# Graph convolution and adjacency-weighted attention with normalisations over sixteen graphs

A Trainium2 kernel in raw Bass, and a series of changes to it. Each change is traced through the code, then its result is given.

The kernel pipelines sixteen graphs of 512 nodes and 256 features: turn g computes the attention of graph g, runs the convolution of graph g + 1 and finishes the output normalisation of graph g - 1. `each_turn` writes out three turns at each end and runs graphs 2 to 13 in a loop, two per trip. Operands of the main products are split into a high and a low f32r part by the scalar, vector and GPSIMD engines, and the tensor engine sums three products per pair in PSUM. `xin`, `adj` and `yout` have two slots by graph parity, while `u`, `var2`, `rstd2` and `shift2` have one copy that every graph reuses. All order between engines comes from counting semaphores, awaited mostly through `reach` and `reach_dma` with thresholds computed from the graph number.

## The inputs

The reference program's inputs, by name, type and shape:

~~~text
x: float32 [16, 512, 256]
adj: float32 [16, 512, 512]
L0_gnn_kernel: float32 [256, 256]
L1_gnn_Wq_w: float32 [256, 256]
L1_gnn_Wq_b: float32 [256]
L1_gnn_Wk_w: float32 [256, 256]
L1_gnn_Wk_b: float32 [256]
L1_gnn_Wv_w: float32 [256, 256]
L1_gnn_Wv_b: float32 [256]
~~~

## The kernel

This version passes the check below.

~~~python
import concourse.bass as bass
from concourse import mybir
from contextlib import ExitStack
P = 128
GRAPHS = 16
NODES = 512
FEATURES = 256
BLOCKS = NODES // P
CHUNKS = FEATURES // P
HALF = NODES // 2
VCOLS = FEATURES + 2
BANK = 512
EPS = 1e-5
def build(nc, x, adj_t, w0, wq_bq, wk, wv_t, bq_rep, bk_col, bv_rep, identity, out):
    f32, f32r = mybir.dt.float32, mybir.dt.float32r
    ALU, ACT, AX = mybir.AluOpType, mybir.ActivationFunctionType, mybir.AxisListType
    with ExitStack() as ctx:
        def sbuf(name, shape, dtype=f32):
            return ctx.enter_context(nc.sbuf_tensor(name, shape, dtype))
        def sem(name):
            return ctx.enter_context(nc.semaphore(name))
        adj = sbuf("adj", [P, 2, BLOCKS, NODES])
        xin = sbuf("xin", [P, 2, BLOCKS, FEATURES])
        adj_h = sbuf("adj_h", [P, BLOCKS, NODES], f32r)
        adj_l = sbuf("adj_l", [P, BLOCKS, NODES], f32r)
        x_h = sbuf("x_h", [P, BLOCKS, FEATURES], f32r)
        x_l = sbuf("x_l", [P, BLOCKS, FEATURES], f32r)
        t_h = sbuf("t_h", [P, 2, CHUNKS, HALF], f32r)
        t_l = sbuf("t_l", [P, 2, CHUNKS, HALF], f32r)
        r = sbuf("r", [P, BLOCKS, FEATURES])
        x1 = sbuf("x1", [P, BLOCKS, FEATURES])
        x1b = sbuf("x1b", [P, BLOCKS, FEATURES])
        x1t_h = sbuf("x1t_h", [P, CHUNKS, NODES], f32r)
        x1t_l = sbuf("x1t_l", [P, CHUNKS, NODES], f32r)
        y_h = sbuf("y_h", [P, CHUNKS, NODES], f32r)
        y_l = sbuf("y_l", [P, CHUNKS, NODES], f32r)
        v_h = sbuf("v_h", [P, BLOCKS, VCOLS], f32r)
        v_l = sbuf("v_l", [P, BLOCKS, VCOLS], f32r)
        c_key = sbuf("c_key", [P, BLOCKS])
        expo = sbuf("expo", [P, BLOCKS, NODES])
        wgt = sbuf("wgt", [P, BLOCKS, NODES])
        wgt_h = sbuf("wgt_h", [P, BLOCKS, NODES], f32r)
        wgt_l = sbuf("wgt_l", [P, BLOCKS, NODES], f32r)
        u = sbuf("u", [P, BLOCKS, FEATURES])
        yout = sbuf("yout", [P, 2, BLOCKS, FEATURES])
        xmax = sbuf("xmax", [P, BLOCKS])
        mask = sbuf("mask", [P, BLOCKS])
        neg_half = sbuf("neg_half", [P, BLOCKS])
        stats1 = sbuf("stats1", [P, BLOCKS, 6])
        mv1 = sbuf("mv1", [P, BLOCKS, 2])
        var1 = sbuf("var1", [P, BLOCKS])
        rstd1 = sbuf("rstd1", [P, BLOCKS])
        mrstd1 = sbuf("mrstd1", [P, BLOCKS])
        shift1 = sbuf("shift1", [P, BLOCKS])
        rsum = sbuf("rsum", [P, BLOCKS])
        stats2 = sbuf("stats2", [P, BLOCKS, 6])
        mv2 = sbuf("mv2", [P, BLOCKS, 2])
        var2 = sbuf("var2", [P, BLOCKS])
        rstd2 = sbuf("rstd2", [P, BLOCKS])
        shift2 = sbuf("shift2", [P, BLOCKS])
        ident = sbuf("ident", [P, P])
        w0_f = sbuf("w0_f", [P, CHUNKS, FEATURES])
        w0_h = sbuf("w0_h", [P, CHUNKS, FEATURES], f32r)
        w0_l = sbuf("w0_l", [P, CHUNKS, FEATURES], f32r)
        wq_f = sbuf("wq_f", [P, CHUNKS, VCOLS])
        wk_f = sbuf("wk_f", [P, CHUNKS, FEATURES])
        wv_f = sbuf("wv_f", [P, CHUNKS, VCOLS])
        wv_h = sbuf("wv_h", [P, CHUNKS, VCOLS], f32r)
        wv_l = sbuf("wv_l", [P, CHUNKS, VCOLS], f32r)
        wqk_h = sbuf("wqk_h", [P, CHUNKS, FEATURES], f32r)
        wqk_l = sbuf("wqk_l", [P, CHUNKS, FEATURES], f32r)
        bqr = sbuf("bqr", [P, CHUNKS, P])
        bkc = sbuf("bkc", [P, CHUNKS])
        bv = sbuf("bv", [P, FEATURES])
        y_bias = sbuf("y_bias", [P, CHUNKS])
        bqbk = sbuf("bqbk", [P, 1])
        psum = ctx.enter_context(nc.psum_tensor("psum", [P, 8, BANK], f32))
        Y_BANK = [0, 1]
        V_BANK = 2
        S_BANK = [6, 7, 0, 1]
        T_BANK = [2, 3]
        O_BANK = [4, 5]
        X1T_BANK = [4, 5]
        Q_BANK = [6, 7, 3, 2]
        FOLD_BANK = [0, 1]
        BIAS_BANK = 6
        x_in = [sem("x_in0"), sem("x_in1")]
        adj_in = [sem("adj_in0"), sem("adj_in1")]
        adj0_in = [sem(f"adj0_in{k}") for k in range(BLOCKS)]
        stored = [sem("stored0"), sem("stored1")]
        last_stored = [sem("last_stored0"), sem("last_stored1")]
        w0_in, wk_in, wq_in, wv_in, bv_in, id_in = (
            sem(n) for n in ("w0_in", "wk_in", "wq_in", "wv_in", "bv_in", "id_in"))
        bk_in, bqr_in = sem("bk_in"), sem("bqr_in")
        const_set, w0h_out, w0l_out = sem("const_set"), sem("w0h_out"), sem("w0l_out")
        fold_mm, bias_mm, bias_out = sem("fold_mm"), sem("bias_mm"), sem("bias_out")
        wqkh_out, wqkl_out = sem("wqkh_out"), sem("wqkl_out")
        wvc_out, wvh_out, wvl_out = sem("wvc_out"), sem("wvh_out"), sem("wvl_out")
        xh_out, xl_out = sem("xh_out"), sem("xl_out")
        adjh_out, adjl_out = sem("adjh_out"), sem("adjl_out")
        t_mm, th_out, tl_out = sem("t_mm"), sem("th_out"), sem("tl_out")
        o_mm, r_out = sem("o_mm"), sem("r_out")
        mask_max, mask_out = sem("mask_max"), sem("mask_out")
        mv1_out, var1_out = sem("mv1_out"), sem("var1_out")
        rstd1_out, mrstd1_out = sem("rstd1_out"), sem("mrstd1_out")
        shift1_out, x1_out, x1_out_act = sem("shift1_out"), sem("x1_out"), sem("x1_out_act")
        x1b_out = sem("x1b_out")
        x1t_mm, x1th_out, x1tl_out = sem("x1t_mm"), sem("x1th_out"), sem("x1tl_out")
        y_mm, yh_out, yl_out = sem("y_mm"), sem("yh_out"), sem("yl_out")
        v_mm, vh_out, vl_out = sem("v_mm"), sem("vh_out"), sem("vl_out")
        c_out = sem("c_out")
        s_mm, exp_out = sem("s_mm"), sem("exp_out")
        wgt_out, wgth_out, wgtl_out = sem("wgt_out"), sem("wgth_out"), sem("wgtl_out")
        q_mm, rsum_out, u_out = sem("q_mm"), sem("rsum_out"), sem("u_out")
        mv2_out, var2_out, rstd2_out, shift2_out = sem("mv2_out"), sem("var2_out"), sem("rstd2_out"), sem("shift2_out")
        norm_out = sem("norm_out")
        def reach(engine, semaphore, i, m, each, nth):
            value = m * each + nth
            if isinstance(i, int):
                if i * each + value > 0:
                    engine.wait_ge(semaphore, i * each + value)
            else:
                engine.wait_ge(semaphore, i * each + value)
        def reach_dma(engine, by_parity, i, m, earlier=0):
            value = 16 * (m // 2 + 1 - earlier)
            if isinstance(i, int):
                if 8 * i + value > 0:
                    engine.wait_ge(by_parity[m % 2], 8 * i + value)
            else:
                engine.wait_ge(by_parity[m % 2], i * 8 + value)
        def exists(i, m):
            return not isinstance(i, int) or 0 <= i + m < GRAPHS
        def is_first(i, m):
            return isinstance(i, int) and i + m == 0
        def is_last(i, m):
            return isinstance(i, int) and i + m == GRAPHS - 1
        def each_turn(engine, turn):
            for b in range(-1, 2):
                turn(0, b)
            with engine.Fori(1, GRAPHS // 2 - 1) as pair:
                for m in range(2):
                    turn(pair * 2, m)
            for b in range(GRAPHS - 2, GRAPHS + 1):
                turn(0, b)
        def graph(dram, i, m):
            return dram[bass.ds(i + m, 1), :, :].rearrange("g p n -> (g p) n")
        def passes(high, low, moving_high, moving_low):
            return ((high, moving_high), (high, moving_low), (low, moving_high))
        def low_last(high, low, moving_high, moving_low):
            return ([(high, mv, c) for c in range(CHUNKS) for mv in (moving_high, moving_low)]
                    + [(low, moving_high, c) for c in range(CHUNKS)])
        block = ctx.enter_context(nc.Block())
        @block.sync
        def _(sp):
            def load_x(i, m):
                sp.dma_start(xin[:, m % 2].rearrange("p k f -> p (k f)"), graph(x, i, m)).then_inc(x_in[m % 2], 16)
            def store_pair(pair):
                cols = slice(2 * pair * FEATURES, 2 * (pair + 1) * FEATURES)
                sp.dma_start(out[GRAPHS - 1, :, cols],
                             yout[:, (GRAPHS - 1) % 2, 2 * pair:2 * pair + 2, :].rearrange("p k f -> p (k f)")
                             ).then_inc(last_stored[pair], 16)
            def load_adj(i, m):
                sp.dma_start(adj[:, m % 2].rearrange("p k n -> p (k n)"), graph(adj_t, i, m)).then_inc(adj_in[m % 2], 16)
            load_x(0, 0)
            for k in range(BLOCKS):
                sp.dma_start(adj[:, 0, k, :], adj_t[0, :, k * NODES:(k + 1) * NODES]).then_inc(adj0_in[k], 16)
            for tile, dram, loaded in ((w0_f, w0, w0_in), (wk_f, wk, wk_in), (wq_f, wq_bq, wq_in), (wv_f, wv_t, wv_in)):
                sp.dma_start(tile[:, :, :].rearrange("p k f -> p (k f)"), dram).then_inc(loaded, 16)
            sp.dma_start(ident[:, :], identity).then_inc(id_in, 16)
            sp.dma_start(bkc[:, :], bk_col).then_inc(bk_in, 16)
            sp.dma_start(bqr[:, :, :].rearrange("p k f -> p (k f)"), bq_rep).then_inc(bqr_in, 16)
            sp.dma_start(bv[:, :], bv_rep).then_inc(bv_in, 16)
            load_x(0, 1)
            load_adj(0, 1)
            def turn(i, m):
                if exists(i, m) and exists(i, m + 2):
                    reach(sp, r_out, i, m, 2, 2)
                    load_x(i, m + 2)
                if exists(i, m - 1):
                    if is_last(i, m - 1):
                        sp.wait_ge(norm_out, 2 * GRAPHS)
                        store_pair(1)
                    else:
                        reach(sp, norm_out, i, m - 1, 2, 2)
                        sp.dma_start(graph(out, i, m - 1), yout[:, (m - 1) % 2].rearrange("p k f -> p (k f)")
                                     ).then_inc(stored[(m - 1) % 2], 16)
                if exists(i, m) and exists(i, m + 2):
                    reach(sp, wgt_out, i, m, 4, 4)
                    load_adj(i, m + 2)
                if is_last(i, m):
                    sp.wait_ge(norm_out, 2 * GRAPHS - 1)
                    store_pair(0)
            each_turn(sp, turn)
            sp.wait_ge(stored[0], 16 * GRAPHS // 2)
            sp.wait_ge(stored[1], 16 * (GRAPHS // 2 - 1))
            for pair in range(2):
                sp.wait_ge(last_stored[pair], 16)
        @block.tensor
        def _(pe):
            def fold_weights():
                pe.wait_ge(wk_in, 16)
                pe.wait_ge(wq_in, 16)
                for c in range(CHUNKS):
                    for o in range(CHUNKS):
                        last = nc.tensor.matmul(psum[:, FOLD_BANK[c], 0:VCOLS], wk_f[:, o, c * P:(c + 1) * P],
                                                wq_f[:, o, :], start=(o == 0), stop=(o == CHUNKS - 1))
                last.then_inc(fold_mm, 1)
            def fold_biases():
                pe.wait_ge(bk_in, 16)
                pe.wait_ge(bqr_in, 16)
                for c in range(CHUNKS):
                    for o in range(CHUNKS):
                        nc.tensor.matmul(psum[:, BIAS_BANK, c:c + 1], wq_f[:, o, c * P:(c + 1) * P], bkc[:, o:o + 1],
                                         start=(o == 0), stop=(o == CHUNKS - 1))
                for o in range(CHUNKS):
                    last = nc.tensor.matmul(psum[:, BIAS_BANK, CHUNKS:CHUNKS + 1], bqr[:, o, :], bkc[:, o:o + 1],
                                            start=(o == 0), stop=(o == CHUNKS - 1))
                last.then_inc(bias_mm, 1)
            def make_y(i, m):
                order = ([(w, x1t_h, c) for c in range(CHUNKS) for w in (wqk_h, wqk_l)]
                         + [(wqk_h, x1t_l, c) for c in range(CHUNKS)])
                for fo in range(CHUNKS):
                    for n, (w, mv, c) in enumerate(order):
                        if fo == 0 and n % 2 == 0 and n < 2 * CHUNKS:
                            reach(pe, x1th_out, i, m, 2, c + 1)
                        if fo == 0 and n >= 2 * CHUNKS:
                            reach(pe, x1tl_out, i, m, 2, c + 1)
                        last = nc.tensor.matmul(psum[:, Y_BANK[fo], :], w[:, c, fo * P:(fo + 1) * P], mv[:, c, :],
                                                start=(n == 0), stop=(n == len(order) - 1))
                    last.then_inc(y_mm, 1)
            def make_v(i, m):
                reach(pe, u_out, i, m - 1, 4, 4)
                for k in range(BLOCKS):
                    rows = slice(k * P, (k + 1) * P)
                    for n, (st, mv, c) in enumerate(low_last(x1t_h, x1t_l, wv_h, wv_l)):
                        last = nc.tensor.matmul(psum[:, V_BANK + k, 0:VCOLS], st[:, c, rows], mv[:, c, :],
                                                start=(n == 0), stop=(n == 3 * CHUNKS - 1))
                    if k % 2:
                        last.then_inc(v_mm, 1)
            def make_scores(i, m):
                reach(pe, yh_out, i, m, 2, 2)
                reach(pe, yl_out, i, m, 2, 2)
                for k in range(BLOCKS):
                    rows = slice(k * P, (k + 1) * P)
                    for n, (st, mv, c) in enumerate(low_last(y_h, y_l, x1t_h, x1t_l)):
                        last = nc.tensor.matmul(psum[:, S_BANK[k], :], st[:, c, rows], mv[:, c, :],
                                                start=(n == 0), stop=(n == 3 * CHUNKS - 1))
                    last.then_inc(s_mm, 1)
            def make_t(i, m):
                reach(pe, xh_out, i, m, 1, 1)
                reach(pe, xl_out, i, m, 1, 1)
                reach(pe, vl_out, i, m - 1, 2, 2)
                for half in range(2):
                    nodes = slice(half * HALF, (half + 1) * HALF)
                    for f in range(CHUNKS):
                        cols = slice(f * P, (f + 1) * P)
                        for k in range(BLOCKS):
                            if half == 0 and f == 0:
                                reach(pe, adjh_out, i, m, 4, k + 1)
                                reach(pe, adjl_out, i, m, 4, k + 1)
                            for n, (st, mv) in enumerate(passes(x_h, x_l, adj_h, adj_l)):
                                last = nc.tensor.matmul(psum[:, T_BANK[half], f * HALF:(f + 1) * HALF],
                                                        st[:, k, cols], mv[:, k, nodes],
                                                        start=(k == 0 and n == 0), stop=(k == BLOCKS - 1 and n == 2))
                    last.then_inc(t_mm, 1)
            def make_o(i, m):
                for half in range(2):
                    reach(pe, th_out, i, m, 2, half + 1)
                    for k in range(2):
                        rows = slice(k * P, (k + 1) * P)
                        for n, (st, mv, c) in enumerate(low_last(t_h, t_l, w0_h, w0_l)):
                            if k == 0 and n == 2 * CHUNKS:
                                reach(pe, tl_out, i, m, 2, half + 1)
                            last = nc.tensor.matmul(psum[:, O_BANK[half], k * FEATURES:(k + 1) * FEATURES],
                                                    st[:, half, c, rows], mv[:, c, :],
                                                    start=(n == 0), stop=(n == 3 * CHUNKS - 1))
                    last.then_inc(o_mm, 1)
            def make_attention(i, m, q):
                if q == 0:
                    reach(pe, vh_out, i, m, 2, 2)
                    reach(pe, vl_out, i, m, 2, 2)
                rows = slice(q * P, (q + 1) * P)
                for k in range(BLOCKS):
                    if q == 0:
                        reach(pe, wgth_out, i, m, 4, k + 1)
                        reach(pe, wgtl_out, i, m, 4, k + 1)
                    for n, (st, mv) in enumerate(passes(wgt_h, wgt_l, v_h, v_l)):
                        last = nc.tensor.matmul(psum[:, Q_BANK[q], 0:VCOLS], st[:, k, rows], mv[:, k, :],
                                                start=(k == 0 and n == 0), stop=(k == BLOCKS - 1 and n == 2))
                last.then_inc(q_mm, 1)
            def make_x1t(i, m):
                for k in range(BLOCKS):
                    if k % 2 == 0:
                        reach(pe, x1_out, i, m, 2, k // 2 + 1)
                    else:
                        reach(pe, x1_out_act, i, m, 2, k // 2 + 1)
                    for c in range(CHUNKS):
                        last = nc.tensor.transpose(psum[:, X1T_BANK[c], k * P:(k + 1) * P],
                                                   x1[:, k, c * P:(c + 1) * P], ident[:, :])
                last.then_inc(x1t_mm, 1)
            def turn(i, m):
                if exists(i, m):
                    if is_first(i, m):
                        pe.wait_ge(wqkh_out, 1)
                        pe.wait_ge(wqkl_out, 1)
                    make_y(i, m)
                    if is_first(i, m):
                        pe.wait_ge(wvh_out, 1)
                        pe.wait_ge(wvl_out, 1)
                    make_v(i, m)
                    make_scores(i, m)
                if exists(i, m + 1):
                    make_t(i, m + 1)
                    if is_first(i, m + 1):
                        pe.wait_ge(w0h_out, 1)
                        pe.wait_ge(w0l_out, 1)
                    make_o(i, m + 1)
                    if is_first(i, m + 1):
                        fold_weights()
                if exists(i, m):
                    for q in range(3):
                        make_attention(i, m, q)
                if exists(i, m + 1):
                    if is_first(i, m + 1):
                        pe.wait_ge(id_in, 16)
                    make_x1t(i, m + 1)
                    if is_first(i, m + 1):
                        fold_biases()
                if exists(i, m):
                    make_attention(i, m, 3)
            each_turn(pe, turn)
        @block.scalar
        def _(act):
            flat = lambda t: t[:, :, :].rearrange("p a b -> p (a b)")
            nc.scalar.preload_act_table(ACT.Exp)
            def split_x(i, m):
                reach_dma(act, x_in, i, m)
                nc.scalar.activation(flat(x_h), xin[:, m % 2].rearrange("p k f -> p (k f)"), ACT.Copy).then_inc(xh_out, 1)
            def split_adj(i, m, k):
                if is_first(i, m):
                    act.wait_ge(adj0_in[k], 16)
                elif k == 0:
                    reach_dma(act, adj_in, i, m, earlier=(m + 1) % 2)
                nc.scalar.activation(adj_h[:, k, :], adj[:, m % 2, k, :], ACT.Copy).then_inc(adjh_out, 1)
            split_x(0, 0)
            def normalise(i, m, pair):
                reach(act, shift2_out, i, m, 2, pair + 1)
                if pair == 0:
                    reach_dma(act, stored, i, m - 2)
                for k in (2 * pair, 2 * pair + 1):
                    last = nc.scalar.activation(yout[:, m % 2, k, :], u[:, k, :], ACT.Identity,
                                                bias=shift2[:, k:k + 1], scale=rstd2[:, k:k + 1])
                last.then_inc(norm_out, 1)
            def turn(i, m):
                now, after = exists(i, m), exists(i, m + 1)
                if after:
                    split_adj(i, m + 1, 0)
                    split_adj(i, m + 1, 1)
                for fo in range(CHUNKS):
                    if now:
                        if is_first(i, m) and fo == 0:
                            act.wait_ge(bias_out, 1)
                        reach(act, y_mm, i, m, 2, fo + 1)
                        nc.scalar.activation(y_h[:, fo, :], psum[:, Y_BANK[fo], :], ACT.Identity,
                                             bias=y_bias[:, fo:fo + 1]).then_inc(yh_out, 1)
                    if after:
                        split_adj(i, m + 1, 2 + fo)
                if is_first(i, m + 1):
                    act.wait_ge(w0_in, 16)
                    nc.scalar.activation(flat(w0_h), flat(w0_f), ACT.Copy).then_inc(w0h_out, 1)
                if now:
                    for pair in range(2):
                        reach(act, v_mm, i, m, 2, pair + 1)
                        nc.scalar.activation(v_h[:, 2 * pair:2 * pair + 2, 0:FEATURES],
                                             psum[:, V_BANK + 2 * pair:V_BANK + 2 * pair + 2, 0:FEATURES],
                                             ACT.Copy).then_inc(vh_out, 1)
                if exists(i, m - 1) and not is_last(i, m):
                    if not is_last(i, m - 1):
                        normalise(i, m - 1, 0)
                    normalise(i, m - 1, 1)
                def split_weights(k):
                    reach(act, wgt_out, i, m, 4, k + 1)
                    nc.scalar.activation(wgt_h[:, k, :], wgt[:, k, :], ACT.Copy).then_inc(wgth_out, 1)
                if now:
                    reach(act, c_out, i, m, 1, 1)
                    for k in range(BLOCKS):
                        reach(act, s_mm, i, m, 4, k + 1)
                        nc.scalar.activation(expo[:, k, :], psum[:, S_BANK[k], :], ACT.Exp,
                                             bias=c_key[:, k:k + 1]).then_inc(exp_out, 1)
                        if k:
                            split_weights(k - 1)
                    split_weights(BLOCKS - 1)
                if after:
                    for half in range(2):
                        reach(act, t_mm, i, m + 1, 2, half + 1)
                        nc.scalar.activation(t_h[:, half].rearrange("p c n -> p (c n)"), psum[:, T_BANK[half], :],
                                             ACT.Copy).then_inc(th_out, 1)
                if exists(i, m + 2) and exists(i, m + 1):
                    split_x(i, m + 2)
                if after:
                    for half in range(2):
                        k = 2 * half + 1
                        reach(act, shift1_out, i, m + 1, 2, half + 1)
                        nc.scalar.activation(x1[:, k, :], r[:, k, :], ACT.Identity, bias=shift1[:, k:k + 1],
                                             scale=mrstd1[:, k:k + 1]).then_inc(x1_out_act, 1)
                if is_first(i, m + 1):
                    act.wait_ge(fold_mm, 1)
                    nc.scalar.activation(wqk_h[:, :, :], psum[:, 0:2, 0:FEATURES], ACT.Copy).then_inc(wqkh_out, 1)
                    act.wait_ge(wvc_out, 1)
                    nc.scalar.activation(flat(wv_h), flat(wv_f), ACT.Copy).then_inc(wvh_out, 1)
                if after:
                    reach(act, x1t_mm, i, m + 1, 1, 1)
                    for c in range(CHUNKS):
                        nc.scalar.activation(x1t_h[:, c, :], psum[:, X1T_BANK[c], :], ACT.Copy).then_inc(x1th_out, 1)
                if is_last(i, m):
                    normalise(i, m - 1, 0)
                    normalise(i, m - 1, 1)
                    normalise(i, m, 0)
            each_turn(act, turn)
        @block.vector
        def _(dve):
            flat = lambda t: t[:, :, :].rearrange("p a b -> p (a b)")
            as32 = lambda ap: ap.bitcast(f32)
            nc.vector.memset(neg_half[:, :], -0.5).then_inc(const_set, 1)
            nc.vector.memset(as32(v_h[:, :, FEATURES:FEATURES + 1]), 1.0)
            nc.vector.memset(as32(v_h[:, :, FEATURES + 1:VCOLS]), 0.0)
            nc.vector.memset(as32(v_l[:, :, FEATURES:VCOLS]), 0.0)
            def find_mask(i, m):
                reach_dma(dve, x_in, i, m)
                nc.vector.tensor_reduce(xmax[:, :], xin[:, m % 2], AX.X, ALU.max,
                                        apply_absolute_value=True).then_inc(mask_max, 1)
                reach(dve, mask_max, i, m, 1, 1)
                nc.vector.tensor_scalar(mask[:, :], xmax[:, :], 0.0, None, ALU.is_gt).then_inc(mask_out, 1)
            def add_attention(i, m, queries):
                for q in queries:
                    reach(dve, q_mm, i, m, 4, q + 1)
                    nc.vector.reciprocal(rsum[:, q:q + 1], psum[:, Q_BANK[q], FEATURES:FEATURES + 1]).then_inc(rsum_out, 1)
                if queries[0] == 0:
                    reach(dve, x1b_out, i, m, 1, 1)
                for q in queries:
                    reach(dve, rsum_out, i, m, 4, q + 1)
                    nc.vector.scalar_tensor_tensor(u[:, q, :], psum[:, Q_BANK[q], 0:FEATURES], rsum[:, q:q + 1],
                                                   x1b[:, q, :], ALU.mult, ALU.add).then_inc(u_out, 1)
            def sum_statistics(i, m, queries):
                for q in queries:
                    reach(dve, u_out, i, m, 4, q + 1)
                    nc.vector.bn_stats(stats2[:, q, :], u[:, q, :])
            def find_variances(i, m, pairs):
                dve.drain()
                for pair in pairs:
                    for q in (2 * pair, 2 * pair + 1):
                        last = nc.vector.bn_aggr(mv2[:, q, :], stats2[:, q, :])
                    last.then_inc(mv2_out, 1)
                for pair in pairs:
                    blocks = slice(2 * pair, 2 * pair + 2)
                    reach(dve, mv2_out, i, m, 2, pair + 1)
                    nc.vector.tensor_scalar(var2[:, blocks], mv2[:, blocks, 1], EPS, None, ALU.add).then_inc(var2_out, 1)
            def find_shift(i, m, pair):
                blocks = slice(2 * pair, 2 * pair + 2)
                reach(dve, rstd2_out, i, m, 2, pair + 1)
                nc.vector.scalar_tensor_tensor(shift2[:, blocks], mv2[:, blocks, 0], -1.0, rstd2[:, blocks],
                                               ALU.mult, ALU.mult).then_inc(shift2_out, 1)
            def turn(i, m):
                now, after = exists(i, m), exists(i, m + 1)
                if exists(i, m - 1):
                    if is_last(i, m - 1):
                        for q in (2, 3):
                            add_attention(i, m - 1, (q,))
                            sum_statistics(i, m - 1, (q,))
                        find_variances(i, m - 1, (1,))
                        find_shift(i, m - 1, 1)
                    else:
                        add_attention(i, m - 1, (2, 3))
                        sum_statistics(i, m - 1, (0, 1))
                if is_first(i, m + 1):
                    for k in range(BLOCKS):
                        dve.wait_ge(adjh_out, k + 1)
                        nc.vector.tensor_tensor(adj_l[:, k, :], adj[:, 0, k, :], as32(adj_h[:, k, :]),
                                                ALU.subtract).then_inc(adjl_out, 1)
                for fo in range(CHUNKS):
                    if now:
                        reach(dve, yh_out, i, m, 2, fo + 1)
                        nc.vector.scalar_tensor_tensor(y_l[:, fo, :], psum[:, Y_BANK[fo], :], y_bias[:, fo:fo + 1],
                                                       as32(y_h[:, fo, :]), ALU.add, ALU.subtract).then_inc(yl_out, 1)
                    if exists(i, m - 1) and not is_last(i, m - 1):
                        if fo == 0:
                            sum_statistics(i, m - 1, (2, 3))
                            find_variances(i, m - 1, (0, 1))
                        else:
                            find_shift(i, m - 1, 0)
                            find_shift(i, m - 1, 1)
                if now:
                    for pair in range(2):
                        reach(dve, vh_out, i, m, 2, pair + 1)
                        if pair == 1:
                            nc.vector.tensor_scalar(c_key[:, :], psum[:, V_BANK:V_BANK + BLOCKS, FEATURES],
                                                    bqbk[:, 0:1], None, ALU.add).then_inc(c_out, 1)
                        nc.vector.tensor_tensor(v_l[:, 2 * pair:2 * pair + 2, 0:FEATURES],
                                                psum[:, V_BANK + 2 * pair:V_BANK + 2 * pair + 2, 0:FEATURES],
                                                as32(v_h[:, 2 * pair:2 * pair + 2, 0:FEATURES]),
                                                ALU.subtract).then_inc(vl_out, 1)
                if after:
                    find_mask(i, m + 1)
                def split_weights(k):
                    reach(dve, wgth_out, i, m, 4, k + 1)
                    nc.vector.tensor_tensor(wgt_l[:, k, :], wgt[:, k, :], as32(wgt_h[:, k, :]),
                                            ALU.subtract).then_inc(wgtl_out, 1)
                if now:
                    for k in range(BLOCKS):
                        reach(dve, exp_out, i, m, 4, k + 1)
                        nc.vector.tensor_tensor(wgt[:, k, :], expo[:, k, :], adj[:, m % 2, k, :],
                                                ALU.mult).then_inc(wgt_out, 1)
                        if k:
                            split_weights(k - 1)
                    split_weights(BLOCKS - 1)
                if after:
                    for half in range(2):
                        reach(dve, th_out, i, m + 1, 2, half + 1)
                        nc.vector.tensor_tensor(t_l[:, half].rearrange("p c n -> p (c n)"), psum[:, T_BANK[half], :],
                                                as32(t_h[:, half].rearrange("p c n -> p (c n)")),
                                                ALU.subtract).then_inc(tl_out, 1)
                    for half in range(2):
                        blocks = slice(2 * half, 2 * half + 2)
                        reach(dve, o_mm, i, m + 1, 2, half + 1)
                        nc.vector.scalar_tensor_tensor(r[:, blocks, :].rearrange("p k f -> p (k f)"),
                                                       psum[:, O_BANK[half], :], 0.0,
                                                       xin[:, (m + 1) % 2, blocks, :].rearrange("p k f -> p (k f)"),
                                                       ALU.max, ALU.add).then_inc(r_out, 1)
                        reach(dve, r_out, i, m + 1, 2, half + 1)
                        for k in (2 * half, 2 * half + 1):
                            nc.vector.bn_stats(stats1[:, k, :], r[:, k, :])
                        dve.drain()
                        for k in (2 * half, 2 * half + 1):
                            last = nc.vector.bn_aggr(mv1[:, k, :], stats1[:, k, :])
                        last.then_inc(mv1_out, 1)
                        reach(dve, mv1_out, i, m + 1, 2, half + 1)
                        nc.vector.tensor_scalar(var1[:, blocks], mv1[:, blocks, 1], EPS, None, ALU.add).then_inc(var1_out, 1)
                    reach(dve, mask_out, i, m + 1, 1, 1)
                    reach(dve, x1b_out, i, m, 1, 1)
                    for half in range(2):
                        blocks = slice(2 * half, 2 * half + 2)
                        reach(dve, rstd1_out, i, m + 1, 2, half + 1)
                        nc.vector.tensor_tensor(mrstd1[:, blocks], rstd1[:, blocks], mask[:, blocks],
                                                ALU.mult).then_inc(mrstd1_out, 1)
                        reach(dve, mrstd1_out, i, m + 1, 2, half + 1)
                        k = 2 * half
                        nc.vector.scalar_tensor_tensor(shift1[:, k + 1:k + 2], mv1[:, k + 1, 0:1], -1.0,
                                                       mrstd1[:, k + 1:k + 2], ALU.mult, ALU.mult).then_inc(shift1_out, 1)
                        nc.vector.tensor_scalar(x1[:, k, :], r[:, k, :], mv1[:, k, 0:1], mrstd1[:, k:k + 1],
                                                ALU.subtract, ALU.mult).then_inc(x1_out, 1)
                if is_last(i, m):
                    dve.wait_ge(norm_out, 2 * (GRAPHS - 1))
                if now:
                    add_attention(i, m, (0, 1))
                if is_first(i, m + 1):
                    dve.wait_ge(wqkh_out, 1)
                    nc.vector.tensor_tensor(wqk_l[:, :, :], psum[:, 0:2, 0:FEATURES], as32(wqk_h[:, :, :]),
                                            ALU.subtract).then_inc(wqkl_out, 1)
                    dve.wait_ge(wv_in, 16)
                    nc.vector.tensor_copy(wv_f[:, :, FEATURES], psum[:, 0:2, FEATURES]).then_inc(wvc_out, 1)
                if after:
                    for c in range(CHUNKS):
                        reach(dve, x1th_out, i, m + 1, 2, c + 1)
                        nc.vector.tensor_tensor(x1t_l[:, c, :], psum[:, X1T_BANK[c], :], as32(x1t_h[:, c, :]),
                                                ALU.subtract).then_inc(x1tl_out, 1)
                if is_last(i, m):
                    sum_statistics(i, m, (0, 1))
                    find_variances(i, m, (0,))
                    find_shift(i, m, 0)
                if is_first(i, m + 1):
                    dve.wait_ge(bias_mm, 1)
                    nc.vector.tensor_copy(bqbk[:, :], psum[:, BIAS_BANK, CHUNKS:CHUNKS + 1])
                    nc.vector.tensor_copy(y_bias[:, :], psum[:, BIAS_BANK, 0:CHUNKS]).then_inc(bias_out, 1)
            each_turn(dve, turn)
        @block.gpsimd
        def _(pool):
            flat = lambda t: t[:, :, :].rearrange("p a b -> p (a b)")
            as32 = lambda ap: ap.bitcast(f32)
            def split_x(i, m):
                reach(pool, xh_out, i, m, 1, 1)
                nc.gpsimd.tensor_tensor(flat(x_l), xin[:, m % 2].rearrange("p k f -> p (k f)"), as32(flat(x_h)),
                                        ALU.subtract).then_inc(xl_out, 1)
            def find_deviation(i, m, pair):
                blocks = slice(2 * pair, 2 * pair + 2)
                reach(pool, var2_out, i, m, 2, pair + 1)
                nc.gpsimd.tensor_tensor(rstd2[:, blocks], var2[:, blocks], neg_half[:, blocks],
                                        ALU.pow).then_inc(rstd2_out, 1)
            split_x(0, 0)
            pool.wait_ge(w0h_out, 1)
            nc.gpsimd.tensor_tensor(flat(w0_l), flat(w0_f), as32(flat(w0_h)), ALU.subtract).then_inc(w0l_out, 1)
            pool.wait_ge(const_set, 1)
            def turn(i, m):
                if exists(i, m - 1):
                    if not is_last(i, m - 1):
                        find_deviation(i, m - 1, 0)
                    find_deviation(i, m - 1, 1)
                if exists(i, m + 1) and not is_first(i, m + 1):
                    for k in range(BLOCKS):
                        reach(pool, adjh_out, i, m + 1, 4, k + 1)
                        nc.gpsimd.tensor_tensor(adj_l[:, k, :], adj[:, (m + 1) % 2, k, :], as32(adj_h[:, k, :]),
                                                ALU.subtract).then_inc(adjl_out, 1)
                if exists(i, m):
                    if is_first(i, m):
                        pool.wait_ge(bv_in, 16)
                    reach(pool, x1_out, i, m, 2, 2)
                    reach(pool, x1_out_act, i, m, 2, 2)
                    nc.gpsimd.tensor_tensor(x1b[:, :, :], x1[:, :, :],
                                            bv[:, :].unsqueeze(1).to_broadcast([P, BLOCKS, FEATURES]),
                                            ALU.add).then_inc(x1b_out, 1)
                if exists(i, m + 1):
                    for half in range(2):
                        blocks = slice(2 * half, 2 * half + 2)
                        reach(pool, var1_out, i, m + 1, 2, half + 1)
                        nc.gpsimd.tensor_tensor(rstd1[:, blocks], var1[:, blocks], neg_half[:, blocks],
                                                ALU.pow).then_inc(rstd1_out, 1)
                if is_first(i, m + 1):
                    pool.wait_ge(wvh_out, 1)
                    nc.gpsimd.tensor_tensor(flat(wv_l), flat(wv_f), as32(flat(wv_h)), ALU.subtract).then_inc(wvl_out, 1)
                if exists(i, m + 2) and exists(i, m + 1):
                    split_x(i, m + 2)
                if is_last(i, m):
                    find_deviation(i, m, 0)
            each_turn(pool, turn)
def kernel(x, adj, L0_gnn_kernel, L1_gnn_Wq_w, L1_gnn_Wq_b, L1_gnn_Wk_w, L1_gnn_Wk_b, L1_gnn_Wv_w, L1_gnn_Wv_b):
    import numpy as np
    import concourse.bacc as bacc
    from concourse import mybir as mb
    from concourse.bass_utils import run_bass_kernel_spmd
    def by_partition(a):
        a = np.asarray(a)
        *lead, rows, n = a.shape
        a = a.reshape(*lead, rows // P, P, n)
        return np.ascontiguousarray(np.moveaxis(a, -3, -2).reshape(*lead, P, rows // P * n))
    wv_t = np.asarray(L1_gnn_Wv_w).T
    wv_t = np.concatenate([wv_t, np.zeros((FEATURES, VCOLS - FEATURES), wv_t.dtype)], axis=1)
    bq = np.asarray(L1_gnn_Wq_b)[:, None]
    wq_bq = np.concatenate([np.asarray(L1_gnn_Wq_w), bq, np.zeros_like(bq)], axis=1)
    ins = {
        "x": by_partition(x),
        "adj_t": by_partition(np.swapaxes(np.asarray(adj), 1, 2)),
        "w0": by_partition(L0_gnn_kernel),
        "wq_bq": by_partition(wq_bq),
        "wk": by_partition(L1_gnn_Wk_w),
        "wv_t": by_partition(wv_t),
        "bq_rep": by_partition(np.repeat(bq, P, axis=1)),
        "bk_col": by_partition(np.asarray(L1_gnn_Wk_b)[:, None]),
        "bv_rep": np.ascontiguousarray(np.repeat(np.asarray(L1_gnn_Wv_b)[None, :], P, axis=0)),
        "identity": np.eye(P, dtype=np.float32),
    }
    nc = bacc.Bacc("TRN2", target_bir_lowering=False, num_devices=1)
    args = [nc.dram_tensor(f"in_{n}", a.shape, mb.dt.from_np(a.dtype), kind="ExternalInput").ap() for n, a in ins.items()]
    out = nc.dram_tensor("out", (GRAPHS, P, BLOCKS * FEATURES), mb.dt.float32, kind="ExternalOutput").ap()
    build(nc, *args, out)
    got = run_bass_kernel_spmd(nc, [{f"in_{n}": a for n, a in ins.items()}], core_ids=[0]).results[0]["out"]
    return np.ascontiguousarray(
        got.reshape(GRAPHS, P, BLOCKS, FEATURES).transpose(0, 2, 1, 3).reshape(GRAPHS, NODES, FEATURES))
~~~

## The check

Each version is built for the chip and then run in the instruction-level simulator with its race detector on. The run must end, and the outputs must be finite and agree with the reference within bounds. A version can fail by a data race (a PSUM bank conflict among them), a semaphore race, a deadlock, NaN or inf, wrong values, a read of memory that it has not written, or a refusal by the build. The simulator fills memory that was never written with NaN and refuses most reads of bytes that still belong to an earlier tile.

## Change 1, to the kernel above

~~~diff
--- before.py
+++ after.py
@@ -217,16 +217,16 @@
                                             start=(o == 0), stop=(o == CHUNKS - 1))
                 last.then_inc(bias_mm, 1)
             def make_y(i, m):
-                order = ([(w, x1t_h, c) for c in range(CHUNKS) for w in (wqk_h, wqk_l)]
-                         + [(wqk_h, x1t_l, c) for c in range(CHUNKS)])
+                reach(pe, x1th_out, i, m, 2, 2)
                 for fo in range(CHUNKS):
-                    for n, (w, mv, c) in enumerate(order):
-                        if fo == 0 and n % 2 == 0 and n < 2 * CHUNKS:
-                            reach(pe, x1th_out, i, m, 2, c + 1)
-                        if fo == 0 and n >= 2 * CHUNKS:
-                            reach(pe, x1tl_out, i, m, 2, c + 1)
-                        last = nc.tensor.matmul(psum[:, Y_BANK[fo], :], w[:, c, fo * P:(fo + 1) * P], mv[:, c, :],
-                                                start=(n == 0), stop=(n == len(order) - 1))
+                    bank = psum[:, Y_BANK[fo], :]
+                    cols = slice(fo * P, (fo + 1) * P)
+                    for n, (w, mv) in enumerate(((wqk_h, x1t_h), (wqk_l, x1t_h), (wqk_h, x1t_l))):
+                        if fo == 0 and n == 2:
+                            reach(pe, x1tl_out, i, m, 2, 2)
+                        for c in range(CHUNKS):
+                            last = nc.tensor.matmul(bank, w[:, c, cols], mv[:, c, :], start=(n == 0 and c == 0),
+                                                    stop=(n == 2 and c == CHUNKS - 1))
                     last.then_inc(y_mm, 1)
             def make_v(i, m):
                 reach(pe, u_out, i, m - 1, 4, 4)
~~~

The change has `make_y` wait for both increments of `x1th_out` at the start and run its matmuls pass by pass, with a single wait on `x1tl_out` before the third pass. Two things are to be checked: whether each matmul's `x1t_h` or `x1t_l` chunk is written before it is read, and whether each `Y_BANK` group starts once, on its first matmul, and accumulates every product.

The scalar engine writes `x1t_h` in two activations per graph, and each raises `x1th_out` by one. `reach(pe, x1th_out, i, m, 2, 2)` asks for 2g + 2 at graph g, so both chunks are written before the first matmul. The vector engine raises `x1tl_out` twice per graph, and the wait under `if fo == 0 and n == 2` also asks for 2g + 2, ahead of every matmul that reads `x1t_l`. The pass for `fo == 1` is issued behind both waits. These producers depend on tensor work of earlier turns, `x1t_mm` among it, and not on `y_mm` of graph g, so waiting for both chunks closes no circle.

For each `fo`, n takes three values and c two, which gives six matmuls. `start=(n == 0 and c == 0)` is true for the first alone, and the other five add to the same columns, covering all three products of both chunks. `Y_BANK` puts the two groups in banks 0 and 1, so the second start leaves the first sum alone. `y_mm` still rises twice per graph, as the scalar engine counts.

Verdict: it passes the check.

Result: the version passed the check.

## Change 2, on top of change 1

~~~diff
--- before.py
+++ after.py
@@ -374,7 +374,7 @@
                         nc.scalar.activation(v_h[:, 2 * pair:2 * pair + 2, 0:FEATURES],
                                              psum[:, V_BANK + 2 * pair:V_BANK + 2 * pair + 2, 0:FEATURES],
                                              ACT.Copy).then_inc(vh_out, 1)
-                if exists(i, m - 1) and not is_last(i, m):
+                if exists(i, m - 1):
                     if not is_last(i, m - 1):
                         normalise(i, m - 1, 0)
                     normalise(i, m - 1, 1)
@@ -413,8 +413,6 @@
                     for c in range(CHUNKS):
                         nc.scalar.activation(x1t_h[:, c, :], psum[:, X1T_BANK[c], :], ACT.Copy).then_inc(x1th_out, 1)
                 if is_last(i, m):
-                    normalise(i, m - 1, 0)
-                    normalise(i, m - 1, 1)
                     normalise(i, m, 0)
             each_turn(act, turn)
         @block.vector
@@ -445,16 +443,14 @@
                 for q in queries:
                     reach(dve, u_out, i, m, 4, q + 1)
                     nc.vector.bn_stats(stats2[:, q, :], u[:, q, :])
-            def find_variances(i, m, pairs):
+            def find_variance(i, m, pair):
+                blocks = slice(2 * pair, 2 * pair + 2)
                 dve.drain()
-                for pair in pairs:
-                    for q in (2 * pair, 2 * pair + 1):
-                        last = nc.vector.bn_aggr(mv2[:, q, :], stats2[:, q, :])
-                    last.then_inc(mv2_out, 1)
-                for pair in pairs:
-                    blocks = slice(2 * pair, 2 * pair + 2)
-                    reach(dve, mv2_out, i, m, 2, pair + 1)
-                    nc.vector.tensor_scalar(var2[:, blocks], mv2[:, blocks, 1], EPS, None, ALU.add).then_inc(var2_out, 1)
+                for q in (2 * pair, 2 * pair + 1):
+                    last = nc.vector.bn_aggr(mv2[:, q, :], stats2[:, q, :])
+                last.then_inc(mv2_out, 1)
+                reach(dve, mv2_out, i, m, 2, pair + 1)
+                nc.vector.tensor_scalar(var2[:, blocks], mv2[:, blocks, 1], EPS, None, ALU.add).then_inc(var2_out, 1)
             def find_shift(i, m, pair):
                 blocks = slice(2 * pair, 2 * pair + 2)
                 reach(dve, rstd2_out, i, m, 2, pair + 1)
@@ -463,15 +459,10 @@
             def turn(i, m):
                 now, after = exists(i, m), exists(i, m + 1)
                 if exists(i, m - 1):
-                    if is_last(i, m - 1):
-                        for q in (2, 3):
-                            add_attention(i, m - 1, (q,))
-                            sum_statistics(i, m - 1, (q,))
-                        find_variances(i, m - 1, (1,))
-                        find_shift(i, m - 1, 1)
-                    else:
-                        add_attention(i, m - 1, (2, 3))
-                        sum_statistics(i, m - 1, (0, 1))
+                    for queries in (((2,), (3,)) if is_last(i, m - 1) else ((2, 3),)):
+                        add_attention(i, m - 1, queries)
+                        sum_statistics(i, m - 1, queries)
+                    find_variance(i, m - 1, 1)
                 if is_first(i, m + 1):
                     for k in range(BLOCKS):
                         dve.wait_ge(adjh_out, k + 1)
@@ -482,13 +473,10 @@
                         reach(dve, yh_out, i, m, 2, fo + 1)
                         nc.vector.scalar_tensor_tensor(y_l[:, fo, :], psum[:, Y_BANK[fo], :], y_bias[:, fo:fo + 1],
                                                        as32(y_h[:, fo, :]), ALU.add, ALU.subtract).then_inc(yl_out, 1)
-                    if exists(i, m - 1) and not is_last(i, m - 1):
-                        if fo == 0:
-                            sum_statistics(i, m - 1, (2, 3))
-                            find_variances(i, m - 1, (0, 1))
-                        else:
+                    if fo == 0 and exists(i, m - 1):
+                        if not is_last(i, m - 1):
                             find_shift(i, m - 1, 0)
-                            find_shift(i, m - 1, 1)
+                        find_shift(i, m - 1, 1)
                 if now:
                     for pair in range(2):
                         reach(dve, vh_out, i, m, 2, pair + 1)
@@ -548,8 +536,6 @@
                                                        mrstd1[:, k + 1:k + 2], ALU.mult, ALU.mult).then_inc(shift1_out, 1)
                         nc.vector.tensor_scalar(x1[:, k, :], r[:, k, :], mv1[:, k, 0:1], mrstd1[:, k:k + 1],
                                                 ALU.subtract, ALU.mult).then_inc(x1_out, 1)
-                if is_last(i, m):
-                    dve.wait_ge(norm_out, 2 * (GRAPHS - 1))
                 if now:
                     add_attention(i, m, (0, 1))
                 if is_first(i, m + 1):
@@ -563,9 +549,10 @@
                         reach(dve, x1th_out, i, m + 1, 2, c + 1)
                         nc.vector.tensor_tensor(x1t_l[:, c, :], psum[:, X1T_BANK[c], :], as32(x1t_h[:, c, :]),
                                                 ALU.subtract).then_inc(x1tl_out, 1)
+                if now:
+                    sum_statistics(i, m, (0, 1))
+                    find_variance(i, m, 0)
                 if is_last(i, m):
-                    sum_statistics(i, m, (0, 1))
-                    find_variances(i, m, (0,))
                     find_shift(i, m, 0)
                 if is_first(i, m + 1):
                     dve.wait_ge(bias_mm, 1)
@@ -591,8 +578,6 @@
             pool.wait_ge(const_set, 1)
             def turn(i, m):
                 if exists(i, m - 1):
-                    if not is_last(i, m - 1):
-                        find_deviation(i, m - 1, 0)
                     find_deviation(i, m - 1, 1)
                 if exists(i, m + 1) and not is_first(i, m + 1):
                     for k in range(BLOCKS):
@@ -618,7 +603,7 @@
                     nc.gpsimd.tensor_tensor(flat(wv_l), flat(wv_f), as32(flat(wv_h)), ALU.subtract).then_inc(wvl_out, 1)
                 if exists(i, m + 2) and exists(i, m + 1):
                     split_x(i, m + 2)
-                if is_last(i, m):
+                if exists(i, m):
                     find_deviation(i, m, 0)
             each_turn(pool, turn)
 def kernel(x, adj, L0_gnn_kernel, L1_gnn_Wq_w, L1_gnn_Wq_b, L1_gnn_Wk_w, L1_gnn_Wk_b, L1_gnn_Wv_w, L1_gnn_Wv_b):
~~~

The change moves pair 0's statistics, variance and deviation to the end of each graph's own turn, returns the late `normalise` calls to their usual place, and drops a vector wait on `norm_out`. Two things are to be checked: whether `normalise` has finished reading `u` before `add_attention` rewrites it, and whether `var2_out`, `rstd2_out` and `shift2_out` still count pairs in the order their waits assume.

In turn g the scalar engine issues `normalise` for graph g - 1 ahead of the `ACT.Exp` activations of graph g, and turn 15 now does the same. The Trainium skill, page "PSUM — Partial Sum Buffer", calls the ScalarE queue a strict FIFO, so `exp_out` covers those reads of `u`. The vector engine awaits `exp_out` up to 4g + 4 before `add_attention(i, m, (0, 1))`, and queries 2 and 3 follow in turn g + 1. Every read of `u` therefore precedes its rewrite, without the dropped wait.

`find_variance(i, m, 0)` ends turn g and `find_variance(i, m - 1, 1)` opens turn g + 1, so `var2_out` reaches 2g + 1, then 2g + 2. `find_deviation` stands at the same two places and raises `rstd2_out` in that order. `find_shift` runs 0 then 1 in turn g + 1. For graph 15, pair 0 ends turn 15 and pair 1 runs in turn 16, so `shift2_out` ends at 31, then 32. Each `find_shift` awaits `rstd2_out` before `var2` is rewritten a graph later. `rstd2` and `shift2` of graph g are written only after `find_variance` of graph g, which lies behind the vector engine's waits on `exp_out` of graph g and so behind `find_shift` and `normalise` for graph g - 1.

Verdict: it passes the check.

Result: the version passed the check.

## Change 3, on top of change 2

~~~diff
--- before.py
+++ after.py
@@ -578,6 +578,8 @@
             pool.wait_ge(const_set, 1)
             def turn(i, m):
                 if exists(i, m - 1):
+                    if not is_last(i, m - 1):
+                        find_deviation(i, m - 1, 0)
                     find_deviation(i, m - 1, 1)
                 if exists(i, m + 1) and not is_first(i, m + 1):
                     for k in range(BLOCKS):
@@ -603,7 +605,7 @@
                     nc.gpsimd.tensor_tensor(flat(wv_l), flat(wv_f), as32(flat(wv_h)), ALU.subtract).then_inc(wvl_out, 1)
                 if exists(i, m + 2) and exists(i, m + 1):
                     split_x(i, m + 2)
-                if exists(i, m):
+                if is_last(i, m):
                     find_deviation(i, m, 0)
             each_turn(pool, turn)
 def kernel(x, adj, L0_gnn_kernel, L1_gnn_Wq_w, L1_gnn_Wq_b, L1_gnn_Wk_w, L1_gnn_Wk_b, L1_gnn_Wv_w, L1_gnn_Wv_b):
~~~

The change moves the GPSIMD call `find_deviation` for pair 0 from the end of a graph's turn to the start of the next, except for the last graph. Two things are to be checked: whether each graph's pairs raise `rstd2_out` once each and in the order `find_shift` counts, and whether `var2` and `rstd2` are read by their consumers before being rewritten for the next graph.

For graphs 0 to 14, GPSIMD now calls pair 0 and then pair 1 at the head of turn g + 1. Inside the loop `is_last` is false because `i` is not an integer, so both run on every trip. Graph 15 has pair 0 under `if is_last(i, m)` in turn 15 and pair 1 in turn 16, where `not is_last(i, m - 1)` skips pair 0. `rstd2_out` thus rises to 2g + 1, then 2g + 2, the counts `find_shift` awaits. The moved call needs `var2_out` at 2g + 1, raised by the vector engine at the end of turn g, so no circle forms.

`var2` for pair 0 is rewritten at the end of turn g + 1, after `find_shift` has awaited 2g + 1 and hence the moved call's read. `rstd2` for graph g is written only after `find_variance(i, m, 0)`, which the vector engine reaches behind `exp_out` of graph g and its own `find_shift` for g - 1. `normalise` for g - 1 lies ahead of those exponentials in the scalar engine's strict FIFO (the Trainium skill, "PSUM — Partial Sum Buffer"), so its reads are finished.

Verdict: it passes the check.

Result: the version passed the check.

## Change 4, to the kernel above

~~~diff
--- before.py
+++ after.py
@@ -548,8 +548,6 @@
                                                        mrstd1[:, k + 1:k + 2], ALU.mult, ALU.mult).then_inc(shift1_out, 1)
                         nc.vector.tensor_scalar(x1[:, k, :], r[:, k, :], mv1[:, k, 0:1], mrstd1[:, k:k + 1],
                                                 ALU.subtract, ALU.mult).then_inc(x1_out, 1)
-                if is_last(i, m):
-                    dve.wait_ge(norm_out, 2 * (GRAPHS - 1))
                 if now:
                     add_attention(i, m, (0, 1))
                 if is_first(i, m + 1):
~~~

The change removes the vector engine's wait on `norm_out` that stood before `add_attention(i, m, (0, 1))` in the last graph's turn. Two things are to be checked: whether another wait orders the scalar engine's reads of `u` in `normalise(i, m - 1, ...)` before `add_attention` rewrites it, and whether `rstd2` and `shift2` keep the previous graph's values until those calls have read them.

In turns 1 to 14 the scalar engine runs `normalise(i, m - 1, ...)` before the `ACT.Exp` activations, so the vector engine's waits on `exp_out` cover the reads of `u`. In turn 15 `not is_last(i, m)` is false, and graph 14's calls stand under `if is_last(i, m)`, after `split_weights(BLOCKS - 1)`. `add_attention(i, m, (0, 1))` then waits for `q_mm` at 61 and 62, `x1b_out` at 16 and its own `rsum_out`. The matmuls behind `q_mm` need `wgth_out` and `wgtl_out` at 64. `wgth_out` reaches 64 on the activation just before the first `normalise`, so this chain stops one activation short. `x1b_out` rests on `x1` of graph 15, made in turn 14. The read of `u[:, 0, :]` for graph 14 and its rewrite for graph 15 have no order.

`rstd2` and `shift2` for pair 0 are rewritten by `find_deviation` and `find_shift` once `var2_out` reaches 31, and `normalise` of graph 14 is equally unordered with them. Those writes follow from statistics of the new `u`, so the race on `u` is met first.

Verdict: it fails with a data race.

Result: the version failed with a data race.

~~~text
RaceCondition: Single-core race (core 0)
WRITE(u) without proper synchronization with prior op READ(u) which is Activation instruction #428, but this WRITE is only synchronized with Activation instructions through #427.
Prior Instruction I-1927 : ACT Activation wait:S[stored0]>=112 out=[dt.float32@yout_set:[[2048, 128], [1, 256]]] in=[dt.float32@u_set:[[1024, 128], [1, 256]], dt.float32@shift2_set:[[4, 128], [1, 1]], dt.float32@rstd2_set:[[4, 128], [1, 1]], 0] func=ActivationFunctionType.Identity 
[cut]
~~~
